# A change to a kernel

A Trainium2 kernel in raw Bass. Each change is traced through the code before it is run; then its result is given, and at the end why.

## The inputs

From the reference program:

~~~python
kernel_name = 'mk_cond_resid_d2_seqx_r8_1a7272'
~~~

The reference program's inputs, by name, type and shape:

~~~text
x: float32 [32, 32, 256]
cond_2048: float32 [32, 256]
L1_cond_ada_w: float32 [256, 1536]
L1_cond_ada_b: float32 [1536]
L1_cond_qkv_w: float32 [256, 6144]
L1_cond_qkv_b: float32 [6144]
L1_cond_out_w: float32 [2048, 256]
L1_cond_out_b: float32 [256]
L1_cond_ffn_w1: float32 [256, 1024]
L1_cond_ffn_b1: float32 [1024]
L1_cond_ffn_w2: float32 [1024, 256]
L1_cond_ffn_b2: float32 [256]
~~~

## The kernel

This version passes the check below. Parts that the changes do not touch are left out, as marked.

~~~python
from contextlib import ExitStack
import concourse.bass as bass
from concourse import mybir
F32 = mybir.dt.float32
F32R = mybir.dt.float32r
ALU = mybir.AluOpType
ACT = mybir.ActivationFunctionType
AX_X = mybir.AxisListType.X
P = 128
HALVES = 2
EPS = 1e-6
def cond_resid_block_kernel(nc, x, cond, ada_w, ada_b, qkv_w, qkv_b, out_w, out_b,
                            ffn_w1, ffn_b1, ffn_w2, ffn_b2, out):
    B, T, C = x.shape
    TOK = B * T
    CT = C // P
    INNER = out_w.shape[0]
    NH = INNER // P
    GH = 4
    NG = NH // GH
    HT = TOK // HALVES
    HB = B // HALVES
    TG = HT // P
    QB = P // T
    MLP = ffn_w1.shape[1]
    MT = MLP // P
    ADA = ada_w.shape[1] // P
    SCALE = float(P) ** -0.5
    PIECE = 512
    UNIT_BANKS = 2 * GH + TG
    assert T == 32 and HT == PIECE and GH * P == PIECE and CT == 2 and MT == 8
    B_QKV, B_ADA = 0, 3 * NH
    B_OUT = B_ADA + ADA
    B_F1 = B_OUT + CT
    B_F2 = B_F1 + MT
    NBIAS = B_F2 + CT
    SHIFT1, SCALE1, GATE1, SHIFT2, SCALE2, GATE2 = range(6)
    ADA1 = 2 * CT
    CHUNKS = [(0, HT // 2), (HT // 2, HT // 2), (HT, HT)]
    NC = len(CHUNKS)
    XCH = HT // 2
    NX = TOK // XCH
    XB_B = XCH // T
    SLOTS = C // QB
    CBLK = SLOTS // NX
    NORMS = CHUNKS + [(0, HT), (HT, HT)]
    with ExitStack() as ctx:
        def sb(name, shape, dt=F32):
            return ctx.enter_context(nc.sbuf_tensor(name, shape, dt))
        def sem(name):
            return ctx.enter_context(nc.semaphore(name))
# ... lines 52 to 56 left out
        raw = sb("raw", [P, 8 * PIECE])
        wh = sb("wh", [P, 8 * PIECE], F32R)
        wl = sb("wl", [P, 8 * PIECE], F32R)
        pool = sb("pool", [P, 16 * PIECE])
        with nc.sbuf_tensor("conv_out", [P, SLOTS, B], F32) as conv_out:
            pass
        pt = sb("pt", [P, HALVES, GH, TG, P])
        with nc.sbuf_tensor("adaw", [P, CT, ada_w.shape[1]], F32) as adaw:
# ... lines 65 to 68 left out
        pe_ = sb("pexp", [P, PIECE])
        pn = sb("pnorm", [P, PIECE])
        ident = sb("ident", [P, P])
        pick = sb("pick", [P, 2, CT, T])
        zrows = sb("zrows", [T - 1, C])
        ones = sb("ones", [P, P])
        rows = sb("rows", [NBIAS, P])
        crow = sb("crow", [B, C])
        bT = sb("bT", [P, NBIAS])
# ... lines 78 to 84 left out
        rs = sb("rs", [P, TG])
        mhalf = sb("mhalf", [P, TG])
        vt = sb("vt", [P, TG, T])
        with nc.sbuf_tensor("toep", [P, QB, T, SLOTS], F32) as toep:
            pass
        hh = sb("hh", [P, MT, HT], F32R)
        hl = sb("hl", [P, MT, HT], F32R)
        q_sb = pool[:, 0:2048].rearrange("p (h t) -> p h t", h=GH)
        k_sb = pool[:, 2048:4096].rearrange("p (h t) -> p h t", h=GH)
        v_sb = pool[:, 4096:8192].rearrange("p (s g n) -> p s g n", s=HALVES, g=TG)
        xtok = pool[:, 6144:8192].rearrange("p (n c) -> p n c", c=C)
        xq = pool[:, 0:2048].rearrange("p (s i n) -> p s i n", s=SLOTS, i=QB)
        hf = q_sb
        sq2 = k_sb
        otok = v_sb
        banks = [ctx.enter_context(nc.psum_tensor(f"bank{i}", [P, 512], F32)) for i in range(8)]
        PB, S_BANK, OB, YB = banks[0:3], banks[3], banks[4:6], banks[6:8]
        XB, CB = PB + YB[0:1], [S_BANK, OB[0], OB[1], YB[1]]
        cond_pad = nc.dram_tensor("cond_padded", [QB, 2 * T - 1, SLOTS], F32)
        def pad_rows(r0, r1):
            return bass.AP(cond_pad, r0 * SLOTS, [[SLOTS, r1 - r0], [(2 * T - 1) * SLOTS, QB], [1, SLOTS]])
        SPREAD_BY_ACT = [(i, g) for g in range(QB) for i in range(QB)][1::3]
        s_x = [sem(f"x_half{n}_loaded") for n in range(HALVES)]
        s_toep = sem("toeplitz_loaded")
        s_tz = (sem("toeplitz_zeroed_by_vector"), sem("toeplitz_zeroed_by_gpsimd"))
        s_xq = (sem("x_by_channel_by_scalar"), sem("x_by_channel_by_vector"))
        s_zr, s_pad = sem("zero_rows_set"), sem("cond_padded_written")
        s_row = [sem("cond_loaded"), sem("biases_loaded")]
        s_adaw = [sem("adaw_first_loaded"), sem("adaw_rest_loaded")]
        s_raw = [sem(f"raw_{n}_loaded") for n in ("q", "k", "v", "o")]
        s_const, s_id0, s_zero = sem("constants_set"), sem("ident_zeroed"), sem("pt_zeroed")
        s_condt, s_cond = sem("cond_transposed"), sem("cond_copied")
        s_bt, s_btc = sem("biases_transposed"), sem("biases_copied")
# ... lines 118 to 121 left out
        s_xc = (sem("xc_copied_by_scalar"), sem("xc_copied_by_vector"))
        s_adap, s_adat = sem("ada_product"), sem("ada_steps")
# ... lines 124 to 126 left out
        s_sc, s_mod, s_x1f = sem("ln_scaled"), sem("ln_normed"), sem("x1_full")
        s_hi, s_lo = sem("x1_high"), sem("x1_low")
        s_whi, s_wlo = sem("weights_high"), sem("weights_low")
        s_proj, s_ev = sem("projections"), sem("projections_copied")
        s_s, s_mx, s_sd, s_e = sem("scores"), sem("score_max"), sem("scores_less_max"), sem("exps")
        s_sum, s_rc, s_pn, s_pt = sem("exp_sums"), sem("sum_recips"), sem("probs"), sem("probs_transposed")
        s_pv, s_ohi, s_olo = sem("attn_out"), sem("attn_out_high"), sem("attn_out_low")
# ... lines 134 to 140 left out
        def part(t, ct, span):
            return t[:, ct, span[0]:span[0] + span[1]]
        def half(t, ct, n):
            return part(t, ct, (n * HT, HT))
        def by_batch(ap):
            return ap.rearrange("p (b t) -> p b t", t=T)
        def ada(chunk, ct, span):
            b0, nb = span[0] // T, span[1] // T
            return adaT[:, CT * chunk + ct, b0:b0 + nb].unsqueeze(2).to_broadcast([P, nb, T])
        def ln_in(n, ct):
            return part(xc if n < NC else yacc, ct, NORMS[n])
        def ln_c(n, ct):
            return part(yacc if n < NC else x0, ct, NORMS[n])
# ... lines 154 to 156 left out
            return half(x0, ct, 1) if n == NC else sq2[:, ct, :]
        STAT_BANK = [S_BANK, OB[0], OB[1], YB[0], OB[0]]
        RSTD_BANK = [S_BANK, OB[0], OB[1], S_BANK, OB[0]]
        ADA_PARTS = [(0, ADA1), (ADA1, ADA)]
        ADA_BANKS = [YB[1], YB[1]]
        ADA_STEPS = [1, 3]
        ALL, FRONT, BACK = slice(0, HT), slice(0, HT // 2), slice(HT // 2, HT)
        FFN2_PIECES = [(0, 0, YB[0][:, ALL], ALL), (0, 1, YB[1][:, ALL], ALL), (1, 0, YB[0][:, ALL], ALL),
                       (1, 1, YB[1][:, FRONT], FRONT), (1, 1, PB[0][:, FRONT], BACK)]
        out_v = out.rearrange("(n q) t c -> (q t) n c", q=QB)
        x_v = x.rearrange("(n q) t c -> (q t) n c", q=QB)
        qkv_v = qkv_w.rearrange("(k p) n -> p k n", p=P)
        block = ctx.enter_context(nc.Block())
        @block.sync
        def _(sp):
            def load_adaw(i, c0, c1):
                sp.dma_start(adaw[:, :, c0:c1], ada_w.rearrange("(k p) n -> p k n", p=P)[:, :, c0:c1])\
                    .then_inc(s_adaw[i], 16)
            def load_group(hg):
                for i in range(3):
                    if not isinstance(hg, int):
                        sp.wait_ge(s_wlo, hg * 8 - 8 + 2 * i + 2)
                    sp.dma_start(raw[:, 1024 * i:1024 * (i + 1)].rearrange("p (k n) -> p k n", k=CT),
                                 qkv_v[:, :, bass.ds(hg * PIECE + i * INNER, PIECE)]).then_inc(s_raw[i], 16)
                if not isinstance(hg, int):
                    sp.wait_ge(s_wlo, hg * 8)
                sp.dma_start(raw[:, 3072:4096].rearrange("p (h n) -> p h n", h=GH),
                             out_w[bass.ds(hg * PIECE, PIECE), :].rearrange("(h p) n -> p h n", p=P))\
                    .then_inc(s_raw[3], 16)
            for n in range(HALVES):
                sp.dma_start(xtok[:, 4 * n:4 * n + 4, :], x_v[:, 4 * n:4 * n + 4, :]).then_inc(s_x[n], 16)
            sp.wait_ge(s_pad, 32)
            for g in (0, 2, 1, 3):
                sp.wait_ge(s_tz[g // 2], g % 2 + 1)
                sp.dma_start(toep[T * g:T * (g + 1), g, :, :].rearrange("p u s -> p (u s)"),
                             bass.AP(cond_pad, g * (2 * T - 1) * SLOTS, [[SLOTS, T], [1, T * SLOTS]]))\
                    .then_inc(s_toep, 16)
            load_adaw(0, 0, ADA1 * P)
            load_adaw(1, ADA1 * P, ADA * P)
            load_group(0)
            with sp.Fori(1, NG) as hg:
                load_group(hg)
            w1_v = ffn_w1.rearrange("(k p) n -> p k n", p=P)
            w2_v = ffn_w2.rearrange("(k p) n -> p k n", p=P)
            for i in range(4):
                sp.wait_ge(s_wlo, 8 * (NG - 1) + 2 * i + 2)
                dst = raw[:, 1024 * i:1024 * (i + 1)]
                if i < 2:
                    sp.dma_start(dst, w1_v[:, i, :]).then_inc(s_raw[i], 16)
                else:
                    sp.dma_start(dst.rearrange("p (k n) -> p k n", k=4), w2_v[:, 4 * (i - 2):4 * (i - 1), :])\
                        .then_inc(s_raw[i], 16)
            for n in range(2 * HALVES):
                sp.wait_ge(s_fe[n % 2], n // 2 + 1)
                sp.dma_start(out_v[:, 2 * n:2 * n + 2, :],
                             otok[:, 0, n, :].rearrange("p (m c) -> p m c", c=C)).then_inc(s_out, 16)
            sp.wait_ge(s_out, 16 * 2 * HALVES)
        @block.gpsimd
        def _(g):
            g.memset(ident[:, :], 0.0).then_inc(s_id0, 1)
            g.wait_ge(s_id0, 1)
            g.affine_select(out=ident[:, :], in_=ident[:, :], compare_op=ALU.not_equal, fill=1.0,
                            base=0, pattern=[[-1, P]], channel_multiplier=1).then_inc(s_const, 1)
            g.memset(ones[:, :], 1.0 / C).then_inc(s_const, 1)
            g.memset(mhalf[:, :], -0.5).then_inc(s_const, 1)
            g.memset(pick[:, :, :, :], 0.0).then_inc(s_id0, 1)
            g.wait_ge(s_id0, 2)
            g.affine_select(out=pick[:, :, :, :], in_=pick[:, :, :, :], compare_op=ALU.not_equal, fill=1.0,
                            base=1 - T, pattern=[[-T, 2], [-2 * T, CT], [1, T]], channel_multiplier=1)\
                .then_inc(s_const, 1)
            for q in (2, 3):
                g.memset(toep[:, q, :, :], 0.0).then_inc(s_tz[1], 1)
            g.wait_ge(s_const, 4)
            def low_parts(hg, pieces):
                for p in pieces:
                    cols = slice(PIECE * p, PIECE * (p + 1))
                    g.wait_ge(s_whi, hg * 8 + (p + 1))
                    g.tensor_tensor(wl[:, cols], raw[:, cols], wh[:, cols].bitcast(F32), ALU.subtract)\
                        .then_inc(s_wlo, 1)
            def rstd(n):
                nt = NORMS[n][1] // P
                g.wait_ge(s_ve, n + 1)
                g.tensor_tensor(rs[:, 0:nt], ve[:, 0:nt], mhalf[:, 0:nt], ALU.pow).then_inc(s_rs, 1)
            rstd(0)
            low_parts(0, range(0, 4))
            rstd(1)
            low_parts(0, range(4, 6))
            g.wait_ge(s_sel, NX)
            g.memset(pt[:, :, :, :, :], 0.0).then_inc(s_zero, 1)
            rstd(2)
            low_parts(0, range(6, 8))
            low_parts(1, range(0, 6))
            with g.Fori(1, NG - 1) as hg:
                low_parts(hg, range(6, 8))
                low_parts(hg + 1, range(0, 6))
            low_parts(NG - 1, range(6, 8))
            low_parts(NG, range(0, 4))
            rstd(3)
            low_parts(NG, range(4, 8))
            def hidden_low(n, m):
                g.wait_ge(s_hhi, MT * n + m + 1)
                g.tensor_tensor(hl[:, m, :], hf[:, m % 4, :], hh[:, m, :].bitcast(F32), ALU.subtract)\
                    .then_inc(s_hlo[0], 1)
            for m in (0, 2, 4):
                hidden_low(0, m)
            rstd(4)
            hidden_low(0, 6)
            for m in (0, 2, 4, 6):
                hidden_low(1, m)
        @block.scalar
        def _(a):
            a.dma_start(crow[:, :], cond).then_inc(s_row[0], 16)
            a.dma_start(pad_rows(0, T), cond.rearrange("k (g s) -> k g s", g=QB)).then_inc(s_pad, 16)
            a.wait_ge(s_zr, 1)
            a.dma_start(pad_rows(T, 2 * T - 1), zrows[:, :].rearrange("k (g s) -> k g s", g=QB)).then_inc(s_pad, 16)
            for at, src in ((B_QKV, qkv_b), (B_ADA, ada_b), (B_OUT, out_b), (B_F1, ffn_b1), (B_F2, ffn_b2)):
                n = src.shape[0] // P
                a.dma_start(rows[at:at + n, :], src.rearrange("(n p) -> n p", p=P)).then_inc(s_row[1], 16)
            def high_parts(hg, pieces):
                first = isinstance(hg, int) and hg == 0
                for p in pieces:
                    cols = slice(PIECE * p, PIECE * (p + 1))
                    if p % 2 == 0:
                        a.wait_ge(s_raw[p // 2], hg * 16 + 16)
                        if not first:
                            if p < 6:
                                a.wait_ge(s_proj, hg * 24 - 8 + 4 * (p // 2))
                            else:
                                a.wait_ge(s_y, hg * 4)
                    a.activation(wh[:, cols], raw[:, cols], ACT.Copy).then_inc(s_whi, 1)
            a.wait_ge(s_const, 3)
            a.activation(rs[:, :], mhalf[:, :], ACT.Copy)
            def conv_copy(k):
                a.wait_ge(s_cv, k + 1)
                a.activation(conv_out[:, CBLK * k:CBLK * (k + 1), :],
                             CB[k][:, :].rearrange("p (s b) -> p s b", b=B), ACT.Copy).then_inc(s_co[0], 1)
            def xc_copy(n):
                a.wait_ge(s_sel, n + 1)
                a.activation(xc[:, :, XCH * n:XCH * (n + 1)],
                             XB[n][:, :].rearrange("p (k t) -> p k t", k=CT), ACT.Copy).then_inc(s_xc[0], 1)
            def group_biases(hg, first, count):
                if not (isinstance(hg, int) and hg == 0):
                    if first == 0:
                        a.wait_ge(s_ev, hg * 24)
                    else:
                        a.wait_ge(s_ohi, hg * 8)
                    a.sem_inc(s_bgfree, 1)
                if isinstance(hg, int) and hg == 0:
                    a.wait_ge(s_btc, 1)
                src = bT[:, B_QKV:B_QKV + 3 * NH].rearrange("p (w g h) -> p w g h", w=3, g=NG)
                a.activation(bg[:, first:first + count, :], src[:, first:first + count, bass.ds(hg, 1), :]
                             .rearrange("p w g h -> p w (g h)"), ACT.Copy).then_inc(s_bg, 1)
            def squares(n):
                for ct in range(CT):
                    a.wait_ge(s_xm, CT * n + ct + 1)
                    a.activation(ln_sq(n, ct), ln_c(n, ct), ACT.Square).then_inc(s_sq, 1)
            def x1_high(n):
                for ct in range(CT):
                    a.wait_ge(s_x1f, CT * n + ct + 1)
                    a.activation(part(x1h, ct, NORMS[n]), ln_c(n, ct), ACT.Copy).then_inc(s_hi, 1)
            for n in range(HALVES):
                a.wait_ge(s_x[n], 16)
            for i, g in SPREAD_BY_ACT:
                a.activation(xq[T * g:T * (g + 1), :, i, :],
                             xtok[T * i:T * (i + 1), :, SLOTS * g:SLOTS * (g + 1)].rearrange("p n s -> p s n"),
                             ACT.Copy).then_inc(s_xq[0], 1)
            a.wait_ge(s_bt, 1)
            a.activation(bT[:, :], CB[2][:, 0:NBIAS], ACT.Copy).then_inc(s_btc, 1)
            conv_copy(0)
            conv_copy(2)
            xc_copy(0)
            squares(0)
            xc_copy(2)
            group_biases(0, 0, 3)
            high_parts(0, range(0, 2))
            squares(1)
            high_parts(0, range(2, 4))
            x1_high(0)
            high_parts(0, range(4, 6))
            def evac(hg, u, j):
                a.wait_ge(s_proj, hg * 24 + (12 * u + j + 1))
                src = PB[j % 3][:, :]
                if j < 2 * GH:
                    dst = (q_sb if j < GH else k_sb)[:, j % GH, :]
                    a.activation(dst, src, ACT.Identity, bias=bg[:, j // GH, j % GH:j % GH + 1])\
                        .then_inc(s_ev, 1)
                else:
                    a.activation(v_sb[:, u, j - 2 * GH, :], src, ACT.Copy).then_inc(s_ev, 1)
# ... lines 345 to 357 left out
            def exps(hg, u):
                a.wait_ge(s_sd, hg * 2 + (u + 1))
                a.activation(pe_[:, :], sd[:, :], ACT.Exp, scale=SCALE).then_inc(s_e, 1)
# ... lines 361 to 441 left out
            for n in range(HALVES):
                a.wait_ge(s_ft, 2 * n + 2)
                a.activation(otok[:, 0, 2 * n + 1, :], OB[1][:, :], ACT.Copy).then_inc(s_fe[1], 1)
        @block.vector
        def _(v):
            v.memset(zrows[:, :], 0.0).then_inc(s_zr, 1)
            for q in (0, 1):
                v.memset(toep[:, q, :, :], 0.0).then_inc(s_tz[0], 1)
            v.wait_ge(s_condt, 1)
            v.tensor_copy(condT[:, :, :], CB[3][:, 0:CT * B].rearrange("p (k b) -> p k b", k=CT))\
                .then_inc(s_cond, 1)
            def conv_copy(k):
                v.wait_ge(s_cv, k + 1)
                v.tensor_copy(conv_out[:, CBLK * k:CBLK * (k + 1), :],
                              CB[k][:, :].rearrange("p (s b) -> p s b", b=B)).then_inc(s_co[1], 1)
            def xc_copy(n):
                v.wait_ge(s_sel, n + 1)
                v.tensor_copy(xc[:, :, XCH * n:XCH * (n + 1)],
                              XB[n][:, :].rearrange("p (k t) -> p k t", k=CT)).then_inc(s_xc[1], 1)
            def xc_ready(n):
                if n != 1:
# ... lines 463 to 465 left out
            def centre(n):
                v.wait_ge(s_mean, n + 1)
                if n < NC:
                    xc_ready(n)
                else:
                    v.wait_ge(s_in, CT * (n - NC + 1))
                for ct in range(CT):
                    v.tensor_tensor(ln_c(n, ct), ln_in(n, ct), STAT_BANK[n][:, 0:NORMS[n][1]], ALU.subtract)\
                        .then_inc(s_xm, 1)
            def scale_up(n):
                for ct in range(CT):
                    v.wait_ge(s_sq, CT * n + ct + 1)
                    c = by_batch(ln_c(n, ct))
                    v.tensor_tensor(c, c, ada(SCALE1 if n < NC else SCALE2, ct, NORMS[n]), ALU.mult)\
                        .then_inc(s_sc, 1)
            def var_eps(n):
                v.wait_ge(s_var, n + 1)
                if n < 2:
                    nt = NORMS[n][1] // P
                    v.tensor_scalar(ve[:, 0:nt], STAT_BANK[n][:, 0:nt], EPS, None, ALU.add).then_inc(s_ve, 1)
                else:
                    v.transpose(vt[:, :, :], STAT_BANK[n][:, 0:P].rearrange("p (k r) -> p k r", r=T))\
                        .then_inc(s_vt, 1)
                    v.wait_ge(s_vt, n - 1)
                    v.tensor_scalar(ve[:, :], vt[:, :, 0:1].rearrange("p k r -> p (k r)"), EPS, None, ALU.add)\
                        .then_inc(s_ve, 1)
            def norm(n):
                v.wait_ge(s_rb, n + 1)
                v.wait_ge(s_sc, CT * (n + 1))
                for ct in range(CT):
                    v.tensor_tensor(ln_c(n, ct), ln_c(n, ct), RSTD_BANK[n][:, 0:NORMS[n][1]], ALU.mult)\
                        .then_inc(s_mod, 1)
            def shift(n):
                for ct in range(CT):
                    v.wait_ge(s_mod, CT * n + ct + 1)
                    c = by_batch(ln_c(n, ct))
                    v.tensor_tensor(c, c, ada(SHIFT1 if n < NC else SHIFT2, ct, NORMS[n]), ALU.add)\
                        .then_inc(s_x1f, 1)
            def x1_low(n):
                for ct in range(CT):
                    v.wait_ge(s_hi, CT * n + ct + 1)
                    v.tensor_tensor(part(x1l, ct, NORMS[n]), ln_c(n, ct),
                                    part(x1h, ct, NORMS[n]).bitcast(F32), ALU.subtract).then_inc(s_lo, 1)
            def modulation(i):
                (m0, m1), n = ADA_PARTS[i], ADA_PARTS[i][1] - ADA_PARTS[i][0]
                v.wait_ge(s_adap, i + 1)
                v.tensor_tensor(adaT[:, m0:m1, :], ADA_BANKS[i][:, 0:n * B].rearrange("p (m b) -> p m b", b=B),
                                bT[:, B_ADA + m0:B_ADA + m1].unsqueeze(2).to_broadcast([P, n, B]),
                                ALU.add).then_inc(s_adat, 1)
            def one_plus(i, scale):
                v.wait_ge(s_adat, ADA_STEPS[i])
                sc = adaT[:, CT * scale:CT * (scale + 1), :]
                v.tensor_scalar(sc, sc, 1.0, None, ALU.add).then_inc(s_adat, 1)
                v.wait_ge(s_adat, ADA_STEPS[i] + 1)
            def softmax_front(hg, u):
                scores = S_BANK[:, :].rearrange("p (n k) -> p n k", k=T)
                v.wait_ge(s_s, hg * 2 + (u + 1))
                v.tensor_reduce(mx[:, :], scores, AX_X, ALU.max).then_inc(s_mx, 1)
                v.wait_ge(s_mx, hg * 2 + (u + 1))
                v.tensor_tensor(sd[:, :].rearrange("p (n k) -> p n k", k=T), scores,
                                mx[:, :].unsqueeze(2).to_broadcast([P, GH * TG, T]), ALU.subtract)\
                    .then_inc(s_sd, 1)
# ... lines 528 to 544 left out
            def softmax_back(hg, u):
                softmax_probs(hg, u)
                softmax_transpose(hg, u)
# ... lines 548 to 555 left out
            def add_y(hg, prev, first=False):
                hn = prev % 2
                for ct in range(CT):
                    v.wait_ge(s_y, hg * 4 + (2 * prev + ct + 1))
                    if first:
                        v.tensor_copy(half(yacc, ct, hn), YB[ct][:, :]).then_inc(s_ya, 1)
                    else:
                        v.wait_ge(s_ya, hg * 4 + (2 * prev + ct - 3))
                        v.tensor_tensor(half(yacc, ct, hn), half(yacc, ct, hn), YB[ct][:, :], ALU.add)\
                            .then_inc(s_ya, 1)
            def unit(hg, u, first_y=False):
                o_low(hg, u - 1, range(GH))
                add_y(hg, u - 1, first_y)
                softmax_front(hg, u)
                softmax_back(hg, u)
            for n in range(HALVES):
                v.wait_ge(s_x[n], 16)
            for g in range(QB):
                for i in range(QB):
                    if (i, g) not in SPREAD_BY_ACT:
                        v.tensor_copy(xq[T * g:T * (g + 1), :, i, :],
                                      xtok[T * i:T * (i + 1), :, SLOTS * g:SLOTS * (g + 1)]
                                      .rearrange("p n s -> p s n")).then_inc(s_xq[1], 1)
            conv_copy(1)
            conv_copy(3)
            xc_copy(1)
            centre(0)
            v.wait_ge(s_btc, 1)
            modulation(0)
            one_plus(0, SCALE1)
            scale_up(0)
            var_eps(0)
            centre(1)
            norm(0)
            shift(0)
            x1_low(0)
            scale_up(1)
            var_eps(1)
            xc_copy(3)
            norm(1)
            shift(1)
            x1_low(1)
            centre(2)
            modulation(1)
            one_plus(1, SCALE2)
            scale_up(2)
            var_eps(2)
            norm(2)
# ... lines 604 to 651 left out
            def hidden_low(n, m):
                v.wait_ge(s_hhi, MT * n + m + 1)
                v.tensor_tensor(hl[:, m, :], hf[:, m % 4, :], hh[:, m, :].bitcast(F32), ALU.subtract)\
                    .then_inc(s_hlo[1], 1)
# ... lines 656 to 679 left out
            def store_copy(n):
                v.wait_ge(s_ft, 2 * n + 1)
                v.tensor_copy(otok[:, 0, 2 * n, :], S_BANK[:, :]).then_inc(s_fe[0], 1)
# ... lines 683 to 692 left out
        def _(pe):
            pe.wait_ge(s_const, 1)
            pe.wait_ge(s_row[0], 16)
            for ct in range(CT):
                m = pe.transpose(CB[3][:, B * ct:B * (ct + 1)], crow[:, ct * P:(ct + 1) * P], ident[0:B, 0:B])
            m.then_inc(s_condt, 1)
            for n in range(NX):
                pe.wait_ge(s_x[n // 2], 16)
                for i in range(2 * CT):
                    ct, t = divmod(i, 2)
                    pe.matmul(XB[n][:, P * i:P * (i + 1)], xtok[:, 2 * n + t, ct * P:(ct + 1) * P], ident[:, :],
                              start=(i == 0), stop=False, is_transpose=True, skip_group_check=True)
            pe.wait_ge(s_row[1], 16 * 5)
            pe.transpose(CB[2][:, 0:NBIAS], rows[:, :], ident[0:NBIAS, 0:NBIAS]).then_inc(s_bt, 1)
            def conv(k):
                if k == 2:
                    pe.wait_ge(s_btc, 1)
                if k == 3:
                    pe.wait_ge(s_cond, 1)
                for s in range(CBLK):
                    c = CBLK * k + s
                    for j in range(QB):
                        m = pe.matmul(CB[k][T * j:T * (j + 1), B * s:B * (s + 1)], toep[:, j, :, c],
                                      xq[:, c, :, :].rearrange("p i n -> p n i"), start=True, stop=True)
                m.then_inc(s_cv, 1)
            def turn(n):
                if n == 0:
                    pe.wait_ge(s_co[0], 2)
                    pe.wait_ge(s_co[1], 2)
                    pe.wait_ge(s_const, 4)
                tiles = XB[n][:, :].rearrange("p (k b t) -> p k b t", k=CT, b=XB_B)
                for b in range(XB_B):
                    for q in range(QB):
                        s0 = T * (q % 2)
                        m = pe.matmul(tiles[T * q:T * (q + 1), :, b, :], conv_out[:, s0:s0 + T, XB_B * n + b],
                                      pick[:, q // 2, :, :], start=False, stop=(b == XB_B - 1), skip_group_check=True)
                m.then_inc(s_sel, 1)
            pe.wait_ge(s_toep, 16 * QB)
            pe.wait_ge(s_xq[0], len(SPREAD_BY_ACT))
            pe.wait_ge(s_xq[1], QB * QB - len(SPREAD_BY_ACT))
            for k in range(NX):
                conv(k)
            def mean(n):
                if n >= NC:
                    pe.wait_ge(s_in, CT * (n - NC + 1))
                if n in (0, 2):
                    pe.wait_ge(s_xc[0], n // 2 + 1)
                if n in (1, 2):
                    pe.wait_ge(s_xc[1], n)
                for ct in range(CT):
                    m = pe.matmul(STAT_BANK[n][:, 0:NORMS[n][1]], ones[:, :], ln_in(n, ct),
                                  start=(ct == 0), stop=(ct == CT - 1))
                m.then_inc(s_mean, 1)
            def var(n):
                pe.wait_ge(s_sq, CT * (n + 1))
                if n < 2:
                    for t in range(NORMS[n][1] // P):
                        for ct in range(CT):
                            m = pe.matmul(STAT_BANK[n][:, t:t + 1], ln_sq(n, ct)[:, t * P:(t + 1) * P],
                                          ones[:, 0:1], start=(ct == 0), stop=(ct == CT - 1))
                else:
                    for ct in range(CT):
                        for t in range(TG):
                            m = pe.matmul(STAT_BANK[n][T * t:T * (t + 1), 0:P], ones[:, 0:T],
                                          ln_sq(n, ct)[:, t * P:(t + 1) * P], start=(ct == 0), stop=(ct == CT - 1))
                m.then_inc(s_var, 1)
            def spread(n):
                pe.wait_ge(s_rs, n + 1)
                for k in range(NORMS[n][1] // P):
                    if n < 2:
                        dst = RSTD_BANK[n][:, k * P:(k + 1) * P]
                    else:
                        dst = RSTD_BANK[n][:, :].rearrange("p (t k r) -> p k t r", t=TG, r=T)[:, k]
                    m = pe.matmul(dst, rs[:, k:k + 1].to_broadcast([P, P]), ident[:, :], start=True, stop=True)
                m.then_inc(s_rb, 1)
            def modulation(i):
                m0, m1 = ADA_PARTS[i]
                for c in range(m0, m1):
                    for kt in range(CT):
                        m = pe.matmul(ADA_BANKS[i][:, (c - m0) * B:(c - m0 + 1) * B],
                                      adaw[:, kt, c * P:(c + 1) * P], condT[:, kt, :],
                                      start=(kt == 0), stop=(kt == CT - 1))
                m.then_inc(s_adap, 1)
            turn(0)
            turn(1)
            mean(0)
            pe.wait_ge(s_adaw[0], 16)
            modulation(0)
            var(0)
            turn(2)
            mean(1)
            spread(0)
            turn(3)
            var(1)
            pe.wait_ge(s_adaw[1], 16)
            pe.wait_ge(s_adat, ADA_STEPS[0])
            modulation(1)
            def three(dst, w_cols, act, start, stop):
                a_hi, a_lo = act
                pe.matmul(dst, wl[:, w_cols], a_hi, start=start, stop=False)
                pe.matmul(dst, wh[:, w_cols], a_lo, start=False, stop=False)
                return pe.matmul(dst, wh[:, w_cols], a_hi, start=False, stop=stop)
# ... lines 795 to 817 left out
            def project_chunk(chunk, banks_of):
                t0, nt = CHUNKS[chunk]
                toks = slice(t0, t0 + nt)
                for i in banks_of:
                    j = 6 * chunk + i
                    if i % 2 == 0:
                        pe.wait_ge(s_wlo, i + 2)
                    if j >= 3:
                        pe.wait_ge(s_ev, j - 2)
                    if i < 4:
                        for h in range(2):
                            for kt in range(CT):
                                c0 = 1024 * (i // 2) + PIECE * kt + P * (2 * (i % 2) + h)
                                m = three(PB[j % 3][:, nt * h:nt * (h + 1)], slice(c0, c0 + P),
                                          (x1h[:, kt, toks], x1l[:, kt, toks]), kt == 0, kt == CT - 1)
                    else:
                        m = v_tile(PB[j % 3][:, :], t0 + P * (i - 4))
                    m.then_inc(s_proj, 1)
            def scores(hg, u):
                pe.wait_ge(s_ev, hg * 24 + (12 * u + (2 * GH if not (isinstance(hg, int) and hg + u == 0) else 10)))
                if not (isinstance(hg, int) and hg + u == 0):
                    pe.wait_ge(s_sd, hg * 2 + u)
                for h in range(GH):
                    for t in range(TG):
                        for b in range(QB):
                            c = t * P + b * T
                            m = pe.matmul(S_BANK[b * T:(b + 1) * T, (h * TG + t) * T:(h * TG + t + 1) * T],
                                          q_sb[:, h, c:c + T], k_sb[:, h, c:c + T], start=True, stop=True)
                m.then_inc(s_s, 1)
# ... lines 847 to 868 left out
            def unit(hg, u, first=False, last=False):
                project(hg, u, range(0, 4))
                attend(hg, u - 1, 0, first)
                attend(hg, u - 1, 1, first)
                project(hg, u, (4,))
                attend(hg, u - 1, 2, first)
                out_proj(hg, u - 1, 0, first)
                attend(hg, u - 1, 3, first)
                for h in (1, 2, 3):
                    out_proj(hg, u - 1, h, first)
                project(hg, u, (5, 6, 7, 8))
                scores(hg, u)
                if last:
                    mean(3)
                project(hg, u, (9, 10, 11))
                if last:
                    var(3)
            pe.wait_ge(s_lo, CT)
            pe.wait_ge(s_adat, 2)
            project_chunk(0, (0, 1))
            spread(1)
            project_chunk(0, (2, 3))
            mean(2)
            project_chunk(0, (4, 5))
            pe.wait_ge(s_lo, CT * 2)
# ... lines 894 to 898 left out
            scores(0, 0)
            project_chunk(1, (5,))
            pe.wait_ge(s_lo, CT * 3)
            pe.wait_ge(s_adat, ADA_STEPS[1])
            unit(0, 1, first=True)
            with pe.Fori(1, NG - 1) as hg:
                unit(hg, 0)
# ... lines 906 to 971 left out
_INS = ['x', 'cond_2048', 'L1_cond_ada_w', 'L1_cond_ada_b', 'L1_cond_qkv_w', 'L1_cond_qkv_b', 'L1_cond_out_w',
        'L1_cond_out_b', 'L1_cond_ffn_w1', 'L1_cond_ffn_b1', 'L1_cond_ffn_w2', 'L1_cond_ffn_b2']
_OUTS = [((32, 32, 256), 'float32')]
def kernel(**inputs):
# ... lines 976 to 981 left out
    for name in _INS:
        a = _np.ascontiguousarray(inputs[name])
        arrays[f"in_{name}_dram"] = a
        args.append(nc.dram_tensor(f"in_{name}_dram", a.shape, _mybir.dt.from_np(a.dtype), kind="ExternalInput").ap())
    for i, (shape, dtype) in enumerate(_OUTS):
        dt = _mybir.dt.from_np(_np.dtype(dtype))
        args.append(nc.dram_tensor(f"out_{i}_dram", shape, dt, kind="ExternalOutput").ap())
# ... lines 989 to 993 left out
~~~

## The check

Each version is built for the chip and then run in the instruction-level simulator with its race detector on. The run must end, and the outputs must be finite and agree with the reference within bounds. A version can fail by a data race, a semaphore race, a deadlock, NaN or inf, wrong values, a read of memory that it has not written, or a refusal by the build. The simulator fills memory that was never written with NaN and refuses most reads of bytes that still belong to an earlier tile.

## Change 1, to the kernel above

~~~diff
--- before.py
+++ after.py
@@ -58,7 +58,7 @@
         wh = sb("wh", [P, 8 * PIECE], F32R)
         wl = sb("wl", [P, 8 * PIECE], F32R)
         pool = sb("pool", [P, 16 * PIECE])
-        with nc.sbuf_tensor("conv_out", [P, SLOTS, B], F32) as conv_out:
+        with nc.sbuf_tensor("conv_out", [P, B, SLOTS], F32) as conv_out:
             pass
         pt = sb("pt", [P, HALVES, GH, TG, P])
         with nc.sbuf_tensor("adaw", [P, CT, ada_w.shape[1]], F32) as adaw:
@@ -69,7 +69,7 @@
         pe_ = sb("pexp", [P, PIECE])
         pn = sb("pnorm", [P, PIECE])
         ident = sb("ident", [P, P])
-        pick = sb("pick", [P, 2, CT, T])
+        pick = sb("pick", [P, CT, 2, T])
         zrows = sb("zrows", [T - 1, C])
         ones = sb("ones", [P, P])
         rows = sb("rows", [NBIAS, P])
@@ -85,15 +85,15 @@
         rs = sb("rs", [P, TG])
         mhalf = sb("mhalf", [P, TG])
         vt = sb("vt", [P, TG, T])
-        with nc.sbuf_tensor("toep", [P, QB, T, SLOTS], F32) as toep:
+        with nc.sbuf_tensor("toep", [P, SLOTS, QB, T], F32) as toep:
             pass
         hh = sb("hh", [P, MT, HT], F32R)
         hl = sb("hl", [P, MT, HT], F32R)
         q_sb = pool[:, 0:2048].rearrange("p (h t) -> p h t", h=GH)
         k_sb = pool[:, 2048:4096].rearrange("p (h t) -> p h t", h=GH)
         v_sb = pool[:, 4096:8192].rearrange("p (s g n) -> p s g n", s=HALVES, g=TG)
-        xtok = pool[:, 6144:8192].rearrange("p (n c) -> p n c", c=C)
-        xq = pool[:, 0:2048].rearrange("p (s i n) -> p s i n", s=SLOTS, i=QB)
+        xq = pool[:, 0:2048].rearrange("p (b s) -> p b s", b=B)
+        toep_in = pool[:, 2048:4096].rearrange("p (u s) -> p u s", u=T)
         hf = q_sb
         sq2 = k_sb
         otok = v_sb
@@ -103,11 +103,12 @@
         cond_pad = nc.dram_tensor("cond_padded", [QB, 2 * T - 1, SLOTS], F32)
         def pad_rows(r0, r1):
             return bass.AP(cond_pad, r0 * SLOTS, [[SLOTS, r1 - r0], [(2 * T - 1) * SLOTS, QB], [1, SLOTS]])
-        SPREAD_BY_ACT = [(i, g) for g in range(QB) for i in range(QB)][1::3]
-        s_x = [sem(f"x_half{n}_loaded") for n in range(HALVES)]
+        BLOCKS_DVE, BLOCKS_ACT, BLOCKS_POOL = (0, 1), (2,), (3,)
+        s_x = sem("x_loaded")
         s_toep = sem("toeplitz_loaded")
+        s_tp = [sem(f"toeplitz_slots{k}_placed") for k in range(NX)]
         s_tz = (sem("toeplitz_zeroed_by_vector"), sem("toeplitz_zeroed_by_gpsimd"))
-        s_xq = (sem("x_by_channel_by_scalar"), sem("x_by_channel_by_vector"))
+        s_xi = sem("x_in_conv_banks")
         s_zr, s_pad = sem("zero_rows_set"), sem("cond_padded_written")
         s_row = [sem("cond_loaded"), sem("biases_loaded")]
         s_adaw = [sem("adaw_first_loaded"), sem("adaw_rest_loaded")]
@@ -127,6 +128,7 @@
         s_sc, s_mod, s_x1f = sem("ln_scaled"), sem("ln_normed"), sem("x1_full")
         s_hi, s_lo = sem("x1_high"), sem("x1_low")
         s_whi, s_wlo = sem("weights_high"), sem("weights_low")
+        s_vlow = sem("first_v_weights_low")
         s_proj, s_ev = sem("projections"), sem("projections_copied")
         s_s, s_mx, s_sd, s_e = sem("scores"), sem("score_max"), sem("scores_less_max"), sem("exps")
         s_sum, s_rc, s_pn, s_pt = sem("exp_sums"), sem("sum_recips"), sem("probs"), sem("probs_transposed")
@@ -157,14 +159,14 @@
             return half(x0, ct, 1) if n == NC else sq2[:, ct, :]
         STAT_BANK = [S_BANK, OB[0], OB[1], YB[0], OB[0]]
         RSTD_BANK = [S_BANK, OB[0], OB[1], S_BANK, OB[0]]
-        ADA_PARTS = [(0, ADA1), (ADA1, ADA)]
-        ADA_BANKS = [YB[1], YB[1]]
-        ADA_STEPS = [1, 3]
+        ADA_PARTS = [(CT, 2 * CT), (0, CT), (ADA1, 2 * ADA1), (2 * ADA1, ADA)]
+        ADA_BANKS = [YB[0], YB[0], OB[1], YB[1]]
+        ADA_STEPS = [1, 3, 4, 5]
         ALL, FRONT, BACK = slice(0, HT), slice(0, HT // 2), slice(HT // 2, HT)
         FFN2_PIECES = [(0, 0, YB[0][:, ALL], ALL), (0, 1, YB[1][:, ALL], ALL), (1, 0, YB[0][:, ALL], ALL),
                        (1, 1, YB[1][:, FRONT], FRONT), (1, 1, PB[0][:, FRONT], BACK)]
         out_v = out.rearrange("(n q) t c -> (q t) n c", q=QB)
-        x_v = x.rearrange("(n q) t c -> (q t) n c", q=QB)
+        x_v = x.rearrange("b t c -> t b c")
         qkv_v = qkv_w.rearrange("(k p) n -> p k n", p=P)
         block = ctx.enter_context(nc.Block())
         @block.sync
@@ -183,17 +185,20 @@
                 sp.dma_start(raw[:, 3072:4096].rearrange("p (h n) -> p h n", h=GH),
                              out_w[bass.ds(hg * PIECE, PIECE), :].rearrange("(h p) n -> p h n", p=P))\
                     .then_inc(s_raw[3], 16)
-            for n in range(HALVES):
-                sp.dma_start(xtok[:, 4 * n:4 * n + 4, :], x_v[:, 4 * n:4 * n + 4, :]).then_inc(s_x[n], 16)
+            sp.dma_start(pad_rows(0, T), cond.rearrange("k (g s) -> k g s", g=QB)).then_inc(s_pad, 16)
+            for g in (0, 1):
+                sp.dma_start(xq[T * g:T * (g + 1), :, :], x_v[:, :, SLOTS * g:SLOTS * (g + 1)]).then_inc(s_x, 16)
             sp.wait_ge(s_pad, 32)
-            for g in (0, 2, 1, 3):
-                sp.wait_ge(s_tz[g // 2], g % 2 + 1)
-                sp.dma_start(toep[T * g:T * (g + 1), g, :, :].rearrange("p u s -> p (u s)"),
+            for g in range(QB):
+                sp.dma_start(toep_in[T * g:T * (g + 1), :, :].rearrange("p u s -> p (u s)"),
                              bass.AP(cond_pad, g * (2 * T - 1) * SLOTS, [[SLOTS, T], [1, T * SLOTS]]))\
                     .then_inc(s_toep, 16)
             load_adaw(0, 0, ADA1 * P)
+            for at, src in ((B_QKV, qkv_b), (B_ADA, ada_b), (B_OUT, out_b), (B_F1, ffn_b1), (B_F2, ffn_b2)):
+                n = src.shape[0] // P
+                sp.dma_start(rows[at:at + n, :], src.rearrange("(n p) -> n p", p=P)).then_inc(s_row[1], 16)
+            load_group(0)
             load_adaw(1, ADA1 * P, ADA * P)
-            load_group(0)
             with sp.Fori(1, NG) as hg:
                 load_group(hg)
             w1_v = ffn_w1.rearrange("(k p) n -> p k n", p=P)
@@ -222,11 +227,19 @@
             g.memset(pick[:, :, :, :], 0.0).then_inc(s_id0, 1)
             g.wait_ge(s_id0, 2)
             g.affine_select(out=pick[:, :, :, :], in_=pick[:, :, :, :], compare_op=ALU.not_equal, fill=1.0,
-                            base=1 - T, pattern=[[-T, 2], [-2 * T, CT], [1, T]], channel_multiplier=1)\
+                            base=1 - T, pattern=[[-2 * T, CT], [-T, 2], [1, T]], channel_multiplier=1)\
                 .then_inc(s_const, 1)
-            for q in (2, 3):
-                g.memset(toep[:, q, :, :], 0.0).then_inc(s_tz[1], 1)
+            for k in (2, 3):
+                g.memset(toep[:, CBLK * k:CBLK * (k + 1), :, :], 0.0).then_inc(s_tz[1], 1)
             g.wait_ge(s_const, 4)
+            g.wait_ge(s_toep, 16 * QB)
+            g.wait_ge(s_tz[0], 2)
+            g.wait_ge(s_tz[1], 2)
+            for k in range(NX):
+                for q in BLOCKS_POOL:
+                    rows_q, slots = slice(T * q, T * (q + 1)), slice(CBLK * k, CBLK * (k + 1))
+                    g.tensor_copy(toep[rows_q, slots, q, :].rearrange("p s u -> p u s"), toep_in[rows_q, :, slots])\
+                        .then_inc(s_tp[k], 1)
             def low_parts(hg, pieces):
                 for p in pieces:
                     cols = slice(PIECE * p, PIECE * (p + 1))
@@ -237,10 +250,13 @@
                 nt = NORMS[n][1] // P
                 g.wait_ge(s_ve, n + 1)
                 g.tensor_tensor(rs[:, 0:nt], ve[:, 0:nt], mhalf[:, 0:nt], ALU.pow).then_inc(s_rs, 1)
+            g.wait_ge(s_tp[NX - 1], QB)
+            low_parts(0, range(0, 4))
             rstd(0)
-            low_parts(0, range(0, 4))
+            g.wait_ge(s_vlow, 2)
+            g.wait_ge(s_wlo, 4)
+            g.sem_inc(s_wlo, 2)
             rstd(1)
-            low_parts(0, range(4, 6))
             g.wait_ge(s_sel, NX)
             g.memset(pt[:, :, :, :, :], 0.0).then_inc(s_zero, 1)
             rstd(2)
@@ -265,13 +281,11 @@
                 hidden_low(1, m)
         @block.scalar
         def _(a):
-            a.dma_start(crow[:, :], cond).then_inc(s_row[0], 16)
-            a.dma_start(pad_rows(0, T), cond.rearrange("k (g s) -> k g s", g=QB)).then_inc(s_pad, 16)
             a.wait_ge(s_zr, 1)
             a.dma_start(pad_rows(T, 2 * T - 1), zrows[:, :].rearrange("k (g s) -> k g s", g=QB)).then_inc(s_pad, 16)
-            for at, src in ((B_QKV, qkv_b), (B_ADA, ada_b), (B_OUT, out_b), (B_F1, ffn_b1), (B_F2, ffn_b2)):
-                n = src.shape[0] // P
-                a.dma_start(rows[at:at + n, :], src.rearrange("(n p) -> n p", p=P)).then_inc(s_row[1], 16)
+            for g in (2, 3):
+                a.dma_start(xq[T * g:T * (g + 1), :, :], x_v[:, :, SLOTS * g:SLOTS * (g + 1)]).then_inc(s_x, 16)
+            a.dma_start(crow[:, :], cond).then_inc(s_row[0], 16)
             def high_parts(hg, pieces):
                 first = isinstance(hg, int) and hg == 0
                 for p in pieces:
@@ -288,7 +302,7 @@
             a.activation(rs[:, :], mhalf[:, :], ACT.Copy)
             def conv_copy(k):
                 a.wait_ge(s_cv, k + 1)
-                a.activation(conv_out[:, CBLK * k:CBLK * (k + 1), :],
+                a.activation(conv_out[:, :, CBLK * k:CBLK * (k + 1)].rearrange("p b s -> p s b"),
                              CB[k][:, :].rearrange("p (s b) -> p s b", b=B), ACT.Copy).then_inc(s_co[0], 1)
             def xc_copy(n):
                 a.wait_ge(s_sel, n + 1)
@@ -314,25 +328,26 @@
                 for ct in range(CT):
                     a.wait_ge(s_x1f, CT * n + ct + 1)
                     a.activation(part(x1h, ct, NORMS[n]), ln_c(n, ct), ACT.Copy).then_inc(s_hi, 1)
-            for n in range(HALVES):
-                a.wait_ge(s_x[n], 16)
-            for i, g in SPREAD_BY_ACT:
-                a.activation(xq[T * g:T * (g + 1), :, i, :],
-                             xtok[T * i:T * (i + 1), :, SLOTS * g:SLOTS * (g + 1)].rearrange("p n s -> p s n"),
-                             ACT.Copy).then_inc(s_xq[0], 1)
+            a.wait_ge(s_toep, 16 * QB)
+            a.wait_ge(s_tz[0], 2)
+            a.wait_ge(s_tz[1], 2)
+            for k in range(NX):
+                for g in BLOCKS_ACT:
+                    rows_g, slots = slice(T * g, T * (g + 1)), slice(CBLK * k, CBLK * (k + 1))
+                    a.activation(toep[rows_g, slots, g, :].rearrange("p s u -> p u s"), toep_in[rows_g, :, slots],
+                                 ACT.Copy).then_inc(s_tp[k], 1)
+            conv_copy(0)
             a.wait_ge(s_bt, 1)
-            a.activation(bT[:, :], CB[2][:, 0:NBIAS], ACT.Copy).then_inc(s_btc, 1)
-            conv_copy(0)
+            a.activation(bT[:, :], XB[0][:, 0:NBIAS], ACT.Copy).then_inc(s_btc, 1)
+            high_parts(0, range(0, 2))
             conv_copy(2)
+            high_parts(0, range(2, 6))
+            group_biases(0, 0, 3)
             xc_copy(0)
             squares(0)
+            squares(1)
+            x1_high(0)
             xc_copy(2)
-            group_biases(0, 0, 3)
-            high_parts(0, range(0, 2))
-            squares(1)
-            high_parts(0, range(2, 4))
-            x1_high(0)
-            high_parts(0, range(4, 6))
             def evac(hg, u, j):
                 a.wait_ge(s_proj, hg * 24 + (12 * u + j + 1))
                 src = PB[j % 3][:, :]
@@ -445,14 +460,14 @@
         @block.vector
         def _(v):
             v.memset(zrows[:, :], 0.0).then_inc(s_zr, 1)
-            for q in (0, 1):
-                v.memset(toep[:, q, :, :], 0.0).then_inc(s_tz[0], 1)
+            for k in (0, 1):
+                v.memset(toep[:, CBLK * k:CBLK * (k + 1), :, :], 0.0).then_inc(s_tz[0], 1)
             v.wait_ge(s_condt, 1)
             v.tensor_copy(condT[:, :, :], CB[3][:, 0:CT * B].rearrange("p (k b) -> p k b", k=CT))\
                 .then_inc(s_cond, 1)
             def conv_copy(k):
                 v.wait_ge(s_cv, k + 1)
-                v.tensor_copy(conv_out[:, CBLK * k:CBLK * (k + 1), :],
+                v.tensor_copy(conv_out[:, :, CBLK * k:CBLK * (k + 1)].rearrange("p b s -> p s b"),
                               CB[k][:, :].rearrange("p (s b) -> p s b", b=B)).then_inc(s_co[1], 1)
             def xc_copy(n):
                 v.wait_ge(s_sel, n + 1)
@@ -568,21 +583,26 @@
                 add_y(hg, u - 1, first_y)
                 softmax_front(hg, u)
                 softmax_back(hg, u)
-            for n in range(HALVES):
-                v.wait_ge(s_x[n], 16)
-            for g in range(QB):
-                for i in range(QB):
-                    if (i, g) not in SPREAD_BY_ACT:
-                        v.tensor_copy(xq[T * g:T * (g + 1), :, i, :],
-                                      xtok[T * i:T * (i + 1), :, SLOTS * g:SLOTS * (g + 1)]
-                                      .rearrange("p n s -> p s n")).then_inc(s_xq[1], 1)
+            v.wait_ge(s_toep, 16 * QB)
+            v.wait_ge(s_tz[0], 2)
+            v.wait_ge(s_tz[1], 2)
+            for k in range(NX):
+                for g in BLOCKS_DVE:
+                    rows_g, slots = slice(T * g, T * (g + 1)), slice(CBLK * k, CBLK * (k + 1))
+                    v.tensor_copy(toep[rows_g, slots, g, :].rearrange("p s u -> p u s"), toep_in[rows_g, :, slots])\
+                        .then_inc(s_tp[k], 1)
             conv_copy(1)
             conv_copy(3)
-            xc_copy(1)
-            centre(0)
             v.wait_ge(s_btc, 1)
             modulation(0)
             one_plus(0, SCALE1)
+            for p in (4, 5):
+                cols = slice(PIECE * p, PIECE * (p + 1))
+                v.wait_ge(s_whi, p + 1)
+                v.tensor_tensor(wl[:, cols], raw[:, cols], wh[:, cols].bitcast(F32), ALU.subtract).then_inc(s_vlow, 1)
+            centre(0)
+            xc_copy(1)
+            modulation(1)
             scale_up(0)
             var_eps(0)
             centre(1)
@@ -591,13 +611,14 @@
             x1_low(0)
             scale_up(1)
             var_eps(1)
-            xc_copy(3)
             norm(1)
             shift(1)
             x1_low(1)
+            xc_copy(3)
+            modulation(2)
+            modulation(3)
+            one_plus(3, SCALE2)
             centre(2)
-            modulation(1)
-            one_plus(1, SCALE2)
             scale_up(2)
             var_eps(2)
             norm(2)
@@ -696,42 +717,34 @@
             for ct in range(CT):
                 m = pe.transpose(CB[3][:, B * ct:B * (ct + 1)], crow[:, ct * P:(ct + 1) * P], ident[0:B, 0:B])
             m.then_inc(s_condt, 1)
-            for n in range(NX):
-                pe.wait_ge(s_x[n // 2], 16)
-                for i in range(2 * CT):
-                    ct, t = divmod(i, 2)
-                    pe.matmul(XB[n][:, P * i:P * (i + 1)], xtok[:, 2 * n + t, ct * P:(ct + 1) * P], ident[:, :],
-                              start=(i == 0), stop=False, is_transpose=True, skip_group_check=True)
-            pe.wait_ge(s_row[1], 16 * 5)
-            pe.transpose(CB[2][:, 0:NBIAS], rows[:, :], ident[0:NBIAS, 0:NBIAS]).then_inc(s_bt, 1)
+            pe.wait_ge(s_const, 4)
+            pe.wait_ge(s_x, 16 * QB)
+            for k in range(NX):
+                if k == NX - 1:
+                    pe.wait_ge(s_cond, 1)
+                pe.matmul(CB[k][:, :], pick[:, :, :, :].rearrange("p k a u -> p (k a u)"),
+                          xq[:, :, CBLK * k:CBLK * (k + 1)].rearrange("p b s -> p s b"),
+                          start=True, stop=False, skip_group_check=True)
             def conv(k):
-                if k == 2:
-                    pe.wait_ge(s_btc, 1)
-                if k == 3:
-                    pe.wait_ge(s_cond, 1)
+                pe.wait_ge(s_tp[k], QB)
                 for s in range(CBLK):
                     c = CBLK * k + s
-                    for j in range(QB):
-                        m = pe.matmul(CB[k][T * j:T * (j + 1), B * s:B * (s + 1)], toep[:, j, :, c],
-                                      xq[:, c, :, :].rearrange("p i n -> p n i"), start=True, stop=True)
+                    m = pe.matmul(CB[k][:, B * s:B * (s + 1)], toep[:, c, :, :].rearrange("p j u -> p (j u)"),
+                                  xq[:, :, c], start=False, stop=(s == CBLK - 1), skip_group_check=True)
                 m.then_inc(s_cv, 1)
             def turn(n):
                 if n == 0:
                     pe.wait_ge(s_co[0], 2)
                     pe.wait_ge(s_co[1], 2)
-                    pe.wait_ge(s_const, 4)
+                if n == 3:
+                    pe.wait_ge(s_adat, ADA_STEPS[1])
                 tiles = XB[n][:, :].rearrange("p (k b t) -> p k b t", k=CT, b=XB_B)
                 for b in range(XB_B):
                     for q in range(QB):
                         s0 = T * (q % 2)
-                        m = pe.matmul(tiles[T * q:T * (q + 1), :, b, :], conv_out[:, s0:s0 + T, XB_B * n + b],
-                                      pick[:, q // 2, :, :], start=False, stop=(b == XB_B - 1), skip_group_check=True)
+                        m = pe.matmul(tiles[T * q:T * (q + 1), :, b, :], conv_out[:, XB_B * n + b, s0:s0 + T],
+                                      pick[:, :, q // 2, :], start=True, stop=True)
                 m.then_inc(s_sel, 1)
-            pe.wait_ge(s_toep, 16 * QB)
-            pe.wait_ge(s_xq[0], len(SPREAD_BY_ACT))
-            pe.wait_ge(s_xq[1], QB * QB - len(SPREAD_BY_ACT))
-            for k in range(NX):
-                conv(k)
             def mean(n):
                 if n >= NC:
                     pe.wait_ge(s_in, CT * (n - NC + 1))
@@ -773,20 +786,25 @@
                                       adaw[:, kt, c * P:(c + 1) * P], condT[:, kt, :],
                                       start=(kt == 0), stop=(kt == CT - 1))
                 m.then_inc(s_adap, 1)
-            turn(0)
-            turn(1)
-            mean(0)
+            conv(0)
+            conv(1)
+            pe.wait_ge(s_row[1], 16 * 5)
+            pe.transpose(XB[0][:, 0:NBIAS], rows[:, :], ident[0:NBIAS, 0:NBIAS]).then_inc(s_bt, 1)
+            conv(2)
+            conv(3)
             pe.wait_ge(s_adaw[0], 16)
             modulation(0)
+            pe.wait_ge(s_btc, 1)
+            turn(0)
+            mean(0)
+            turn(1)
+            pe.wait_ge(s_adat, ADA_STEPS[0])
+            modulation(1)
             var(0)
-            turn(2)
             mean(1)
             spread(0)
-            turn(3)
+            turn(2)
             var(1)
-            pe.wait_ge(s_adaw[1], 16)
-            pe.wait_ge(s_adat, ADA_STEPS[0])
-            modulation(1)
             def three(dst, w_cols, act, start, stop):
                 a_hi, a_lo = act
                 pe.matmul(dst, wl[:, w_cols], a_hi, start=start, stop=False)
@@ -887,7 +905,14 @@
             pe.wait_ge(s_adat, 2)
             project_chunk(0, (0, 1))
             spread(1)
-            project_chunk(0, (2, 3))
+            pe.wait_ge(s_xc[0], 2)
+            project_chunk(0, (2,))
+            turn(3)
+            pe.wait_ge(s_adaw[1], 16)
+            modulation(2)
+            project_chunk(0, (3,))
+            modulation(3)
+            pe.wait_ge(s_adat, ADA_STEPS[2])
             mean(2)
             project_chunk(0, (4, 5))
             pe.wait_ge(s_lo, CT * 2)
@@ -899,7 +924,7 @@
             scores(0, 0)
             project_chunk(1, (5,))
             pe.wait_ge(s_lo, CT * 3)
-            pe.wait_ge(s_adat, ADA_STEPS[1])
+            pe.wait_ge(s_adat, ADA_STEPS[3])
             unit(0, 1, first=True)
             with pe.Fori(1, NG - 1) as hg:
                 unit(hg, 0)
~~~

### Trace

1. Hunks in order.
- Layouts: `conv_out` becomes [P, B, SLOTS], `pick` [P, CT, 2, T], `toep` [P, SLOTS, QB, T].
- `xtok` goes; `xq` is a [P, B, SLOTS] view of pool 0:2048 and `toep_in` is pool 2048:4096.
- Semaphores: `s_x` is single; `s_tp[4]`, `s_vlow` and an unused `s_xi` are added; `s_xq` goes.
- `ADA_PARTS` has four parts, in banks YB0, YB0, OB1, YB1, with steps 1, 3, 4, 5.
- Sync: x by channel block, pad rows, `toep_in`, biases, and `load_group(0)` before the second adaw load.
- GpSimd: two slot-wise memsets, block 3 placement, weight pieces 4 and 5 handed to DVE, `sem_inc(s_wlo, 2)`.
- Scalar: DMA swap, block 2 placement, bias copy from XB[0], new order of copies.
- Vector: blocks 0 and 1, pieces 4 and 5, four modulations, a later `xc_copy(3)`.
- PE: x enters CB through `pick`; conv accumulates; `turn` becomes `start=True`; `turn(3)` and modulations 2 and 3 move into `project_chunk(0, ...)`.

2. Does the reversed `pick` give back x? The select puts 1 where p = 64k + 32a + 31 - u. Column 64k+32a+u of the flattened operand therefore takes time 31-u of channel block 2k+a. CB[k] thus holds reversed x in columns (s, b). Conv row 32j+u sums `cond_pad[j, p+u, c]` times `xq`, with the same u. `turn` uses `pick[:, :, q // 2, :]`, which reverses once more, so x and the conv term arrive together at time t. Slot s0+s' of block 2k+q//2 is channel 32q+s' of tile k. The values agree with the old sum.

3. Accumulation in CB: the first matmul covers 512 columns (16 slots × 32 batches) of all 128 partitions with `start=True`; the 16 conv matmuls use `start=False` on 32 columns each. The Trainium skill's PSUM page says a matmul without the first flag adds where the bit is set, and the first one set every column. CB[3] = YB1 also held the cond transposes; `pe.wait_ge(s_cond, 1)` precedes k = 3. `turn` matmuls each own a disjoint region and accumulate nothing, so clearing bits harms no data.

4. Who fills `toep`? DVE memsets slots 0:32, GpSimd slots 32:64. Each placing engine waits `s_toep` 64 and both `s_tz` at 2. For k = 0, block 0 writes rows 0:32, slots 0:16, from `toep_in[0:32, :, 0:16]`; for k = 3, block 3 writes rows 96:128, slots 48:64. Increments per k are 2 + 1 + 1 = 4 = QB, which `conv(k)` awaits. Off-diagonal blocks remain zero, so the 128-row product is the four separate convolutions. Input and output start in the same quadrant; all is SBUF, legal for GpSimd.

5. DMA counts: `s_pad` gets 16 from sync and 16 from scalar, awaited at 32 only. `s_x` gets four increments of 16, awaited at 64. Biases total 80 from one queue. Only totals are awaited, so no partial count can stand for another transfer.

6. Pool aliases: `xq` and `toep_in` lie under `q_sb` and `k_sb`. `evac` writes only after `s_proj`, which PE reaches after every conv, and the four convs together had waited for all the `toep_in` copies. Closed. `toep` lies under `hh`/`hl`, which come far later.

7. Does `sem_inc(s_wlo, 2)` overtake anything? GpSimd first waits `s_vlow` 2 and `s_wlo` 4. The value goes 4 to 6 after both DVE subtracts have completed. PE's i = 4 wait of 6, and sync's reload of raw, therefore cover those pieces. DVE waits `s_whi` 5 and 6; scalar issues pieces 0 to 5 in order. GpSimd remains the only engine incrementing `s_wlo`.

8. Bank reuse. XB[0] = PB0 holds the biases until scalar copies them; `s_btc` precedes `turn(0)`. YB0: modulation 0 is read (`s_adat` 1) before modulation 1; that is read (3) before `turn(3)`, which waits `ADA_STEPS[1]`. OB1: `conv_copy(2)` is covered by `s_co`, and modulation 2 is read at 4 before `mean(2)`. YB1: modulation 3 is read at 5 before `unit(0, 1)`. PB2: `s_xc[0]` 2 precedes project 2. PB1: `mean(1)` waited `s_xc[1]` 1. DVE's count is 1, 2 (one_plus), 3, 4, 5, 6, agreeing with the constants. Chunk SCALE1 is columns 2:4, exactly part 0; SCALE2 is 8:10, inside part 3.

9. Do the new orders block? PE `mean(0)` needs `xc_copy(0)`, behind high pieces 0 to 5 and the loads, none of which needs PE results past conv(2) and the bias transpose. DVE `centre(0)`, `xc_copy(1)`, `modulation(1)` match PE `mean(0)`, `turn(1)`, `modulation(1)`. `var(0)` needs `squares(0)`, then `mean(1)` feeds `centre(1)`, which feeds `squares(1)`, issued before `x1_high(0)`; DVE issues `centre(1)` before `norm(0)`. No cycle. `spread(1)` needs only projects 0 and 1 and `rstd(1)`, behind `s_vlow`, which DVE raised early.

10. `turn(3)` now runs late: GpSimd stops at `s_sel` 4 before clearing `pt`, which lies over `conv_out`. Before that it has raised `s_wlo` to 6 and issued `rstd(1)`, so projects 0 to 2 proceed. The wait also protects late reads of `conv_out`.

11. `xc_copy(3)` now follows `x1_low(1)`, and `mean(2)` waits for it. Thus scalar's `x1_high(1)` must come before anything fed by project 4. Its place is in left-out scalar lines. Project 3 waits only `s_ev` 1, so evacuations 0 to 3 ahead of it would be harmless; an evacuation of project 4 ahead would block. The printed lines show no such order.

12. `adaw` is freed and shares bytes with tensors on left-out lines. The last read is modulation 3, before `scores(0, 0)`; `s_adaw[1]` orders its load. No printed writer of that region comes earlier. `xc_ready` is left out too; `centre(0)` now precedes `xc_copy(1)`, but chunk 0 comes only from XB[0], and `mean(0)` asks only `s_xc[0]`.

13. Step 11 leaves a possible hang depending on unseen order; every printed dependency closes. The riskiest new access is the late `turn(3)`, writing YB0 and reading `conv_out`; `pe.wait_ge(s_adat, ADA_STEPS[1])` and `g.wait_ge(s_sel, NX)` close it. The forecast is a pass.

Verdict before the run: it passes the check (chance of passing: 77 in 100).

### Result

The version passed the check. It also gave the right result on a Trainium2 chip.

## Why change 1 passed

A near version failed with a semaphore race:

~~~text
SemaphoreRace: Pool (I-163) increments semaphore 151:weights_low from 4 to 6 and is not ordered after SP (I-3293)'s wait for it >= 2, which can be met by Pool (I-153) (incremented it to 1), Pool (I-155) (incremented it to 2) and also by this update: on hardware the wait may pass after either.
~~~

From that version to this one:

~~~diff
--- before.py
+++ after.py
@@ -255,4 +255,5 @@
             rstd(0)
             g.wait_ge(s_vlow, 2)
+            g.wait_ge(s_wlo, 4)
             g.sem_inc(s_wlo, 2)
             rstd(1)
~~~

The risky spot is `g.sem_inc(s_wlo, 2)`, a bare increment on a semaphore that the Pool subtracts of `low_parts(0, range(0, 4))` also raise, by one each. The near version differs only by lacking `g.wait_ge(s_wlo, 4)`.

The message states the deciding rule: an update must not be able to meet a wait that other, earlier increments are meant to meet. It names SP's wait for `>= 2`. In `load_group(1)` that is `hg * 8 - 8 + 2 * i + 2` at i = 0, likely the named wait. It should be met by I-153 and I-155, likely the subtracts of pieces 0 and 1.

`g.wait_ge(s_vlow, 2)` covers only the DVE pieces 4 and 5, and `rstd(0)` waits on `s_ve`. Neither shows that four Pool subtracts have completed. The PSUM page says of semaphore instructions that the sequencer waits for prior instructions to be dispatched, not to complete, so program order on Pool does not help. If the add came early, SP could reload `raw` under a subtract that still reads it; that outcome is not run.

With the wait, the count is 4 before the add, so SP's wait for 2 was already met by the subtracts. The add only carries 4 to 6, which is what the piece 4 and 5 waiters need.

The trace in hindsight. The forecast was right. Step 7 decided it: it quotes the waits for `s_vlow` 2 and `s_wlo` 4 and takes the count from 4 to 6. It does not say that the `s_wlo` wait guards SP's wait for 2, and step 13 calls the late `turn(3)` the riskiest access instead. The recounts hold: 4 increments of `s_tp` per k, `s_toep` 64, biases 80, `s_adat` 1 to 6, `s_ev` 1 for project 3. Steps 11 and 12 rested on left-out lines: the place of `x1_high(1)` and the buffers under `adaw`. The pass settles the hang doubt of step 11 and, for the simulator, the overlap in step 12.

To carry over. When part of a counted sequence moves to another engine and a bare `sem_inc` makes up its share, check that the add is ordered after the increments that each earlier, lower wait counts, as by a wait on that same semaphore, or after that lower wait itself, so that the add cannot meet it.
